# A change to a kernel

A Trainium2 kernel in raw Bass. Each change is traced through the code before it is run; then its result is given, and at the end why.

## The inputs

From the reference program:

~~~python
kernel_name = 'mk_adaln_d1_jaxref_r4_bd0e4c'
~~~

The reference program's inputs, by name, type and shape:

~~~text
L0_attn_hidden_states: float32 [4, 1024, 256]
L0_attn_Wq: float32 [256, 256]
L0_attn_Wk: float32 [256, 256]
L0_attn_Wv: float32 [256, 256]
L0_attn_Wg: float32 [256, 256]
L0_attn_Wo: float32 [256, 256]
L0_attn_lepe_w: float32 [256, 1, 5]
L0_attn_lepe_b: float32 [256]
L0_ffn_router_weight: float32 [32, 256]
L0_ffn_e_score_bias: float32 [32]
L0_ffn_gate_up_proj: float32 [32, 256, 256]
L0_ffn_down_proj: float32 [32, 256, 128]
L0_ffn_shared_gate_w: float32 [256, 256]
L0_ffn_shared_up_w: float32 [256, 256]
L0_ffn_shared_down_w: float32 [256, 256]
L0_c: float32 [4, 256]
L0_wmod: float32 [256, 1536]
~~~

## The kernel

This version passes the check below. Parts that the changes do not touch are left out, as marked.

~~~python
from contextlib import ExitStack
import numpy as np
import concourse.bass as bass
from concourse import mybir
F32 = mybir.dt.float32
I32 = mybir.dt.int32
U32 = mybir.dt.uint32
ALU = mybir.AluOpType
ACT = mybir.ActivationFunctionType
AX_X = mybir.AxisListType.X
PE, DVE = mybir.EngineType.PE, mybir.EngineType.DVE
P = 128
B, S, D = 4, 1024, 256
H, DK = 8, 32
HW = DK // 2
C = D // P
HC = H // C
VW = P + 2
TILES = S // P
HALF = 512
HALVES = S // HALF
TPH = HALF // P
PAIRS = TILES // 2
T = B * S
NT = T // P
TAPS = 5
PAD = TAPS // 2
E, I, TOPK = 32, 128, 6
WCOLS = C * 2 * I + D
DOWN = C * 2 * I
MOD = 6 * D
EPS = 1e-5
GATE_MIN = 0.25
NORM_MIN = 1e-12
SENTINEL, MARK = -3e38, -2e38
RSQRT_SEED = float(0x5F3759DF)
ROW = D + E + 1
REGION = T + P
BLOCKS = T * TOPK // P + E
SUMS = 3
OUT_ROWS = T + P
BUF = 8
SUM_OF = [u % SUMS for u in range(BUF)]
ADDS = [SUM_OF.count(i) for i in range(SUMS)]
NTH_ADD = [SUM_OF[:u].count(SUM_OF[u]) for u in range(BUF)]
ROUNDS = BLOCKS // BUF
LAPS = 2
UNROLL = LAPS * BUF
PART = TPH
PARTS = NT // PART
ORDER = [0, 1, PARTS - 2, PARTS - 1] + list(range(2, PARTS - 2))
BEFORE = 7
LINKS = 58
def adaln_block_kernel(nc, x, w_q, w_k, w_v, w_g, w_o, lepe_w, lepe_b, w_router, e_bias, w_experts,
                       w_sg, w_su, w_sd, c_t, w_mod, rope_dim, consts, rank_consts, out):
    ctx = ExitStack()
    with ctx:
        def sb(name, shape, dt=F32):
            return ctx.enter_context(nc.sbuf_tensor(name, shape, dt))
        def psum(name, shape):
            return ctx.enter_context(nc.psum_tensor(name, shape, F32))
        def sem(name):
            return ctx.enter_context(nc.semaphore(name))
        rows = nc.dram_tensor("expert_rows", ((E + 1) * REGION, ROW), F32, kind="Internal").ap()
        h2_cols = nc.dram_tensor("h2_cols", (PARTS - 2, P, C, HALF), F32, kind="Internal").ap()
        sums = [nc.dram_tensor(f"expert_sums{i}", (OUT_ROWS, D), F32, kind="Internal").ap() for i in range(SUMS)]
        ps_narrow = psum("ps_narrow", [P, 2, 512])
        ps_wide = psum("ps_wide", [P, 2, 2, 512])
        ps_kv = psum("ps_kv", [P, C, 512])
# ... lines 70 to 72 left out
        ident = cst[:, 0:P]
# ... lines 74 to 78 left out
        before = rcst[:, 0:P]
        ones = rcst[:, P:2 * P]
        base1 = rcst[:, 2 * P:2 * P + E]
        tok0 = rcst[:, 2 * P + E:2 * P + E + TILES]
        block_no = rcst[0:E, 2 * P + E + TILES:2 * P + E + TILES + BLOCKS]
        pad_no = rcst[:, 2 * P + E + TILES + BLOCKS:2 * P + E + TILES + BLOCKS + 1]
        pad_row = sb("pad_row", [P, ROW])
        seen = sb("seen", [P, TILES + 1, E])
        ecol = sb("ecol", [E, 4])
        ecol_i = sb("ecol_i", [E, 2], I32)
        after_blk = sb("after_blk", [E, BLOCKS])
        tab_f = sb("tab_f", [1, 3, BLOCKS])
        table = sb("table", [1, 2, BLOCKS], I32)
        pad_f = sb("pad_f", [1, E])
        pad_at = sb("pad_at", [1, E], I32)
        ARENA = 37500
        arena = sb("arena", [P, ARENA])
        at = [0]
        def take(*shape, overlay=None, rows_=P):
            n = int(np.prod(shape))
            o = at[0] if overlay is None else overlay
            if overlay is None:
                at[0] += n
            assert o + n <= ARENA, (o, n)
            v = arena[0:rows_, o:o + n]
            if len(shape) == 2:
                v = v.rearrange("p (a b) -> p a b", a=shape[0])
            if len(shape) == 3:
                v = v.rearrange("p (a b c) -> p a b c", a=shape[0], b=shape[1])
            return v
        wall = take(E, WCOLS)
        wall_end = at[0]
        at[0] = 0
        fin = [[take(PART, D) for _ in range(SUMS)] for _ in range(PARTS)]
        assert at[0] <= wall_end
        at[0] = 0
        wq = take(C, D)
# ... lines 116 to 122 left out
        EARLY = at[0] // WCOLS
# ... lines 124 to 151 left out
        at[0] = max(at[0], wall_end)
# ... lines 153 to 155 left out
        yb = take(BUF, D, overlay=h2t_at)
        h2_at = at[0]
        h2 = take(TILES, D)
        wgu = take(4, DOWN, overlay=h2_at)
        hrow_at = at[0]
        hrow = take(TILES, ROW)
        xb = take(BUF, ROW, overlay=hrow_at)
# ... lines 163 to 172 left out
        rs_y = take(TILES)
        rs_t = take(TILES)
        mx = take(TILES)
        logit = take(TILES, E)
        prob = take(TILES, E)
        psm = take(TILES)
        score = take(TILES, E + 2)
        left = take(TILES, E + 2)
        top8 = take(TILES, 8)
        comb = take(TILES, E)
        mask = take(TILES, E)
        slot8 = take(TILES, 8)
        tok = take(TILES)
        routing_end, at[0] = at[0], routing_at
        xbt = take(2, C * P)
        hsil = take(2, P)
        hmid = take(2, P)
        at[0] = max(at[0], routing_end)
        wsg = take(C, D)
        wsu = take(C, D)
        wsd = take(C, D)
# ... lines 194 to 197 left out
        LATE = -(-C * HALF // WCOLS)
        mid = [own, take(C, HALF, overlay=(E - LATE) * WCOLS)] + (at_rows + [own]) * 2
        slot_i = sb("slot_i", [P, TILES, 8], U32)
        spare_v, spare_a, spare_p = sb("spare_v", [P, 1]), sb("spare_a", [P, 4]), sb("spare_p", [P, 2])
        s_zero = sem("s_sums_zeroed")
        s_held, s_spare = sem("s_gpsimd_held"), sem("s_spare_zeroed")
        dest = sb("dest", [P, BUF], U32)
        s_w_mod, s_w_proj, s_w = sem("s_modulation_in"), sem("s_projections_in"), sem("s_weights_in")
# ... lines 206 to 209 left out
        s_wall = sem("s_experts_in")
# ... lines 211 to 215 left out
        s_pad_row = sem("s_pad_row")
# ... lines 217 to 248 left out
        s_table = sem("s_table")
        s_xb = [sem(f"s_block_in{i}") for i in range(BUF)]
        s_xbt, s_xbc = sem("s_block_transposed"), sem("s_block_copied")
        s_wgu = sem("s_block_weights_copied")
        s_gu, s_hs, s_hm = sem("s_gate_up"), sem("s_silu"), sem("s_mid")
        s_y, s_yc = sem("s_down"), sem("s_down_weighted")
        s_dest = sem("s_dest")
        s_put = [sem(f"s_added_to_sum{i}") for i in range(SUMS)]
        s_fin = [sem(f"s_outputs_in{i}") for i in range(PARTS)]
        s_pair, s_res = sem("s_pair_added"), sem("s_result")
        block = ctx.enter_context(nc.Block())
        x_v = x.rearrange("b (t p) d -> b p t d", p=P)
        out_v = out.rearrange("b (t p) d -> p (b t) d", p=P)
        GATES = 2 * D
        MOD_LOADS = [(ct, c_t), (wmod[:, :, 0:GATES], w_mod[:, :, 0:GATES])]
        PROJ_LOADS = [(cst[:], consts), (wq, w_q), (wk, w_k), (rdim, rope_dim), (wv, w_v), (wg, w_g),
                      (wmod[:, :, GATES:], w_mod[:, :, GATES:])]
        LOADS = [(rcst[:], rank_consts), (wo, w_o), (lw, lepe_w), (lb, lepe_b), (wr, w_router), (ebias, e_bias)]
        SHARED_LOADS = [(wsg, w_sg), (wsu, w_su), (wsd, w_sd)]
        WAIT_MOD, WAIT_PROJ, WAIT_W = 16 * len(MOD_LOADS), 16 * len(PROJ_LOADS), 16 * len(LOADS)
        def rounds(engine, body):
            body(0, True, False, True)
            with engine.Fori(1, B - 1) as b:
                body(b, True, True, True)
            body(B - 1, True, True, False)
            body(B, False, True, False)
        def expert_of(engine, j):
            return nc.values_load(table[0:1, 0, bass.ds(j, 1)], engines=(engine,), min_val=0, max_val=E - 1,
                                  skip_runtime_bounds_check_because="the table's experts are kept under E when it is made")
        @block.sync
        def _(sp):
# ... lines 280 to 290 left out
            def keep_h2(b):
                sp.wait_ge(s_h2t, (b + 1) * PAIRS)
                for hf in range(HALVES):
                    sp.dma_start(h2_cols[b * HALVES + hf], h2t[:, :, hf * HALF:(hf + 1) * HALF]).then_inc(s_stored, 16)
            for i in range(SUMS):
                sp.dma_start(sums[i].rearrange("(t p) d -> p t d", p=P),
                             pad_row[:, None, 0:D].to_broadcast([P, OUT_ROWS // P, D])).then_inc(s_zero, 16)
            for dst, src in SHARED_LOADS:
                sp.dma_start(dst, src).then_inc(s_shared_in, 16)
            def load_h2(i):
                sp.dma_start(shared_in[i], h2_cols[ORDER[i]]).then_inc(s_h2p[i], 16)
# ... lines 302 to 329 left out
            def load_blocks(g, first_round):
                for u in range(BUF):
                    j = g * BUF + u
                    at_row = sp.value_load(table[0:1, 1, bass.ds(j, 1)], min_val=0, max_val=E * REGION)
                    if not first_round:
                        sp.wait_ge(s_yc, j - BUF + 1)
                    sp.dma_start(xb[:, u, :], rows[bass.ds(at_row, P), :]).then_inc(s_xb[u], 16)
            load_blocks(0, True)
            sp.wait_ge(s_su, 6)
            load_h2(7)
            with sp.Fori(1, ROUNDS) as g:
                load_blocks(g, False)
            for i in range(SUMS):
                sp.wait_ge(s_put[i], 16 * ADDS[i] * ROUNDS)
            sp.wait_ge(s_y, BLOCKS)
            for n in range(PARTS):
                first = ORDER[n] * PART * P
                for k in range(SUMS):
                    sp.dma_start(fin[n][k], sums[k][first:first + PART * P, :].rearrange(
                        "(t p) d -> p t d", p=P)).then_inc(s_fin[n], 16)
        @block.gpsimd
        def _(pool):
            def hold(n):
                pool.wait_ge(s_held, n + 1)
                nc.gpsimd.tensor_tensor(spare_p[:, 0:1], spare_p[:, 1:2], spare_p[:, 1:2], ALU.add).then_inc(s_held, 1)
            nc.gpsimd.memset(spare_p[:], 0.0).then_inc(s_held, 1)
            with pool.Fori(0, B) as b:
                pool.wait_ge(s_slot, b + 2)
                pool.wait_ge(s_hrow, b + 2)
                hold(2 * b)
                for t in range(TILES):
                    for k in range(TOPK):
                        nc.gpsimd.indirect_dma_start(rows, bass.IndirectOffsetOnAxis(ap=slot_i[:, t, k:k + 1], axis=0),
                                                     hrow[:, t, :], None, bounds_check=E * REGION - 1,
                                                     oob_is_err=True).then_inc(s_scat, 16)
                pool.wait_ge(s_scat, (b + 1) * (16 * TILES * TOPK))
                hold(2 * b + 1)
            pool.wait_ge(s_zero, 16 * SUMS)
            def add_blocks(g, first_round):
                for u in range(BUF):
                    j = g * BUF + u
                    pool.wait_ge(s_dest, j + 1)
                    pool.wait_ge(s_yc, j + 1)
                    to = SUM_OF[u]
                    if not (first_round and NTH_ADD[u] == 0):
                        pool.wait_ge(s_put[to], 16 * ADDS[to] * g + 16 * NTH_ADD[u])
                    hold(j + 2 * B)
                    nc.gpsimd.indirect_dma_start(sums[to], bass.IndirectOffsetOnAxis(ap=dest[:, u:u + 1], axis=0),
                                                 yb[:, u, :], None, bounds_check=OUT_ROWS - 1, oob_is_err=True,
                                                 compute_op=ALU.add).then_inc(s_put[to], 16)
            add_blocks(0, True)
            with pool.Fori(1, ROUNDS) as g:
                add_blocks(g, False)
            for n in range(PARTS):
                pool.wait_ge(s_fin[n], 16 * SUMS)
                nc.gpsimd.tensor_tensor(fin[n][1], fin[n][1], fin[n][2], ALU.add).then_inc(s_pair, 1)
        @block.scalar
        def _(act):
            act.wait_ge(s_spare, 1)
            act.wait_ge(s_w_mod, WAIT_MOD)
            nc.scalar.activation(sc, ct, ACT.Silu).then_inc(s_cond, 1)
            def alone(n):
                nc.scalar.copy(spare_a[:, n:n + 1], spare_a[:, 3:4])
# ... lines 393 to 408 left out
            def shared_silu(i):
                act.wait_ge(s_sg, i + 1)
                if i == 2:
                    act.wait_ge(s_hrow, B + 1)
                if i >= 4:
                    act.wait_ge(s_sd, i - 3 if i > 4 else 1)
                nc.scalar.activation(mid[i], ps_wide[:, 0], ACT.Silu).then_inc(s_sgs, 1)
# ... lines 416 to 418 left out
                def copy_h1(b, p):
                    act.wait_ge(s_tr, b * PAIRS + p + 1)
                    for c in range(C):
                        last = nc.scalar.activation(h1t[:, c, p * 2 * P:(p + 1) * 2 * P],
                                                    ps_narrow[:, p % 2, c * 2 * P:(c + 1) * 2 * P], ACT.Identity,
                                                    bias=mod_bcol[:, c:c + 1], scale=mod_bcol[:, C + c:C + c + 1])
                    last.then_inc(s_h1, 1)
                def copy_kv(p):
                    act.wait_ge(s_kvt, b * PAIRS + p + 1)
                    nc.scalar.copy(k_sb[:, 2 * p:2 * p + 2, :], ps_wide[:, p % 2, 0].rearrange("p (t d) -> p t d", d=D))
                    nc.scalar.copy(v_sb[:, 2 * p:2 * p + 2, :, 0:P],
                                   ps_wide[:, p % 2, 1].rearrange("p (t c n) -> p t c n", c=C, n=P)).then_inc(s_kvc, 1)
                def copy_vt(hf, slot):
                    act.wait_ge(s_vp, b * HALVES + hf + 1)
                    for c in range(C):
                        last = nc.scalar.activation(vt[:, c, PAD + hf * HALF:PAD + (hf + 1) * HALF], ps_wide[:, slot, c],
                                                    ACT.Identity, accum_out=vsum_h[:, c, hf:hf + 1])
                    last.then_inc(s_vt, 1)
                def copy_g(hf, slot):
                    act.wait_ge(s_gp, b * HALVES + hf + 1)
                    nc.scalar.copy(gt[:, :, hf * HALF:(hf + 1) * HALF], ps_wide[:, slot]).then_inc(s_g, 1)
# ... lines 440 to 470 left out
                def copy_rows():
                    act.wait_ge(s_held, 2 * b - 1)
                    nc.scalar.copy(hrow[:, :, 0:D], h2).then_inc(s_hrow, 1)
                def exponentials():
                    act.wait_ge(s_lgm, b)
                    nc.scalar.activation(prob, logit, ACT.Exp).then_inc(s_exp, 1)
# ... lines 477 to 505 left out
            def copy_block(j, u, early):
                act.wait_ge(s_xbt, j + 1)
                if not early:
                    act.wait_ge(s_gu, j - 1)
                nc.scalar.copy(xbt[:, u % 2, :], ps_narrow[:, u % 2, 0:C * P]).then_inc(s_xbc, 1)
            def silu(j, u, early):
                act.wait_ge(s_gu, j + 1)
                if not early:
                    act.wait_ge(s_hm, j - 1)
                nc.scalar.activation(hsil[:, u % 2, :], ps_wide[:, 0, u % 2, 0:P], ACT.Silu).then_inc(s_hs, 1)
            def steps(g, first, last):
                for u in range(UNROLL):
                    j = g * UNROLL + u
                    if not (last and u == UNROLL - 1):
                        copy_block(j + 1, u + 1, first and u == 0)
                    silu(j, u, first and u < 2)
            G = BLOCKS // UNROLL
            copy_block(0, 0, True)
            steps(0, True, False)
            with act.Fori(1, G - 1) as g:
                steps(g, False, False)
            steps(G - 1, False, True)
            def put_out(n):
                act.wait_ge(s_res, n + 1)
                tiles = slice(ORDER[n] * PART, (ORDER[n] + 1) * PART)
                act.dma_start(out_v[:, tiles, :], x2[:, tiles, :]).then_inc(s_out, 16)
# ... lines 532 to 537 left out
        def _(pe):
# ... lines 539 to 547 left out
            def mod_rows(b):
                if b:
                    pe.wait_ge(s_mod_row, b)
                else:
                    pe.wait_ge(s_cond_spread, 1)
                for n in range(2):
                    for c in range(C):
                        last = mm(ps_kv[:, n], sc_b[:, c * B + b, :], wmod[:, c, GATES + n * HALF:GATES + (n + 1) * HALF],
                                  start=(c == 0), stop=(c == C - 1))
                last.then_inc(s_mod_sums, 1)
            def shared(w, i, slot, done):
                for m in range(C):
                    for c in range(C):
                        last = mm(ps_wide[:, slot, m], w[:, c, m * P:(m + 1) * P], shared_in[i][:, c, :],
                                  start=(c == 0), stop=(c == C - 1))
                last.then_inc(done, 1)
            def shared_gate(i):
                if i not in (2, 3):
                    pe.wait_ge(s_h2p[i], 16)
                if i:
                    pe.wait_ge(s_sgs, i)
                else:
                    pe.wait_ge(s_shared_in, 16 * len(SHARED_LOADS))
                    pe.wait_ge(s_x2, B * HALVES - 1)
                shared(wsg, i, 0, s_sg)
            def shared_up(i):
                if i:
                    pe.wait_ge(s_sm, i)
                else:
                    pe.wait_ge(s_x2, B * HALVES)
                shared(wsu, i, 1, s_su)
# ... lines 579 to 588 left out
                def turn(src, ready, done, first, p):
                    pe.wait_ge(ready, first + p + 1)
                    for i in range(2):
                        for c in range(C):
                            last = nc.tensor.transpose(ps_narrow[:, p % 2, c * 2 * P + i * P:c * 2 * P + (i + 1) * P],
                                                       src[:, 2 * p + i, c * P:(c + 1) * P], ident)
                    last.then_inc(done, 1)
# ... lines 596 to 604 left out
                def project(w, rhs, hf, slot, done):
                    for m in range(C):
                        for c in range(C):
                            last = mm(ps_wide[:, slot, m], w[:, c, m * P:(m + 1) * P], rhs[:, c, hf * HALF:(hf + 1) * HALF],
                                      start=(c == 0), stop=(c == C - 1))
                    last.then_inc(done, 1)
                def project_out(hf):
                    for i in range(TPH):
                        t = hf * TPH + i
                        for c in range(C):
                            last = mm(ps_wide[:, hf, i // 2, (i % 2) * D:(i % 2 + 1) * D], num[:, hf, c, i * P:(i + 1) * P],
                                      wo_g[:, c, :], start=(c == 0), stop=(c == C - 1))
                    last.then_inc(s_wo, 1)
                def rank():
                    pe.wait_ge(s_mask, b)
                    mm(ps_narrow[:, 1, 0:TILES * E], before, mask, start=True, stop=False)
                    mm(ps_narrow[:, 1, 0:TILES * E], ones, seen[:, 0:TILES, :], start=False, stop=True).then_inc(s_rank, 1)
# ... lines 622 to 712 left out
                    def numerators(hf):
                        for m in range(C):
                            last = mm(ps_kv[:, m] if hf else ps_wide[:, 1, m], kvm[:, m, :],
                                      qt[:, m, hf * HALF:(hf + 1) * HALF], start=True, stop=True)
                        last.then_inc(s_num, 1)
                    def broadcast(hf):
                        for m in range(C):
                            last = mm(ps_wide[:, hf, m], head_rows[:, m * P:(m + 1) * P],
                                      rden_x[:, hf * TPH:(hf + 1) * TPH, :], start=True, stop=True)
                        last.then_inc(s_rdb, 1)
# ... lines 723 to 737 left out
                def turn_next(p):
                    if p == 1 and back:
                        pe.wait_ge(s_taken, b + 1)
                    if p >= 2:
                        pe.wait_ge(s_h1, (b + 1) * PAIRS + p - 1)
                    turn(xhat, s_xhat, s_tr, (b + 1) * PAIRS, p)
# ... lines 744 to 773 left out
            def turn_block(j, n, u, early):
                pe.wait_ge(s_xb[u], (n + 1) * 16)
                if not early:
                    pe.wait_ge(s_xbc, j - 1)
                for c in range(C):
                    last = nc.tensor.transpose(ps_narrow[:, u % 2, c * P:(c + 1) * P], xb[:, u, c * P:(c + 1) * P], ident)
                last.then_inc(s_xbt, 1)
            def gate_up(j, u, early):
                pe.wait_ge(s_xbc, j + 1)
                pe.wait_ge(s_wgu, j + 1)
                if not early:
                    pe.wait_ge(s_hm, j - 1)
                for half in range(2):
                    for c in range(C):
                        first = c * 2 * I + half * I
                        last = mm(ps_wide[:, 0, u % 2, half * P:(half + 1) * P], wgu[:, u % 4, first:first + I],
                                  xbt[:, u % 2, c * P:(c + 1) * P], start=(c == 0), stop=(c == C - 1))
                last.then_inc(s_gu, 1)
            def down(j, e, u, early):
                pe.wait_ge(s_hm, j + 1)
                if not early:
                    pe.wait_ge(s_yc, j - 1)
                mm(ps_wide[:, 1, u % 2, 0:D], hmid[:, u % 2, :], wall[:, bass.ds(e, 1), DOWN:DOWN + D],
                   start=True, stop=True).then_inc(s_y, 1)
            def steps(g, first, last):
                for u in range(UNROLL):
                    j = g * UNROLL + u
                    if not (last and u == UNROLL - 1):
                        turn_block(j + 1, g * LAPS + (u + 1) // BUF, (u + 1) % BUF, first and u == 0)
                    gate_up(j, u, first and u < 2)
                    if not (first and u < 1):
                        down(j - 1, expert_of(PE, j - 1), (u - 1) % BUF, first and u < 3)
            G = BLOCKS // UNROLL
            turn_block(0, 0, 0, True)
            steps(0, True, False)
            with pe.Fori(1, G - 1) as g:
                steps(g, False, False)
            steps(G - 1, False, True)
            down(BLOCKS - 1, expert_of(PE, BLOCKS - 1), BUF - 1, False)
            pe.wait_ge(s_yc, BLOCKS)
            shared_gate(BEFORE)
            shared_up(BEFORE)
# ... lines 816 to 822 left out
        def _(dve):
            v = nc.vector
            linked = [0, 0]
            def link(ins):
                ins.then_inc(s_link, 1)
                linked[1] += 1
                dve.wait_ge(s_link, linked[0] + linked[1])
            def alone():
                v.memset(spare_v[:], 0.0)
# ... lines 832 to 839 left out
            def first_norm(b):
                for t in range(TILES):
                    last = v.tensor_scalar(xhat[:, t:t + 1, :], x2[:, bass.ds(b * TILES + t, 1), :], neg_mean[0][:, t:t + 1],
                                           rs_y[:, t:t + 1], ALU.add, ALU.mult)
                    if t % 2:
                        last.then_inc(s_xhat, 1)
                v.tensor_copy(mod_bcol[:, :, None], mod_col[:, :, bass.ds(b, 1)]).then_inc(s_bcol, 1)
            v.memset(spare_a[:], 0.0).then_inc(s_spare, 1)
            link(v.memset(pad_row[:], 0.0))
            v.memset(seen[:, 0, :], 0.0)
            v.memset(score[:, :, E:E + 2], SENTINEL).then_inc(s_slot, 1)
            v.memset(rden, 0.0).then_inc(s_taken, 1)
            v.memset(vt[:, :, 0:PAD], 0.0)
            v.memset(vt[:, :, PAD + S:PAD + S + PAD], 0.0)
# ... lines 854 to 860 left out
                                 1.0, None, ALU.add))
            first_norm(0)
            dve.wait_ge(s_w, WAIT_W)
            v.tensor_copy(pad_row[:, D + E:ROW], pad_no).then_inc(s_pad_row, 1)
            v.tensor_copy(tok, tok0)
            dve.wait_ge(s_w_proj, WAIT_PROJ)
            def mod_rows(b):
                dve.wait_ge(s_mod_sums, b + 2)
                for i in (0, 3):
                    src = ps_kv[:, i // 2, (i % 2) * D:(i % 2 + 1) * D]
                    size, sign = gate_tmp[:, 0, :], gate_tmp[:, 1, :]
                    link(v.tensor_copy(sign, src))
                    link(v.scalar_tensor_tensor(size, sign, -1.0, sign, ALU.mult, ALU.max))
                    v.tensor_scalar(size, size, GATE_MIN, None, ALU.max)
                    link(v.tensor_scalar(sign, sign, 0.0, 2.0, ALU.is_ge, ALU.mult))
                    link(v.scalar_tensor_tensor(mod_row[:, b, i, :], sign, -1.0, size, ALU.add, ALU.mult))
                v.tensor_copy(mod_row[:, b, 1, :], ps_kv[:, 0, D:2 * D])
                v.tensor_scalar(mod_row[:, b, 2, :], ps_kv[:, 1, 0:D], 1.0, None, ALU.add).then_inc(s_mod_row, 1)
            def gate_of(n):
                return mod_row[:, n * PART // TILES, 3:4, :].to_broadcast([P, PART, D])
            def shared_mid(i):
                dve.wait_ge(s_sgs, i + 1)
                dve.wait_ge(s_su, i + 1)
                v.tensor_tensor(mid[i], mid[i], ps_wide[:, 1], ALU.mult).then_inc(s_sm, 1)
            def shared_add(i):
                dve.wait_ge(s_sd, i + 1)
                by_tile = ps_kv[:].rearrange("p a (t d) -> p (a t) d", d=D)
                part = x2[:, ORDER[i] * PART:(ORDER[i] + 1) * PART, :]
                link(v.tensor_tensor(by_tile, by_tile, gate_of(ORDER[i]), ALU.mult))
                v.tensor_tensor(part, part, by_tile, ALU.add).then_inc(s_sx, 1)
            def body(b, front, back, follows):
# ... lines 892 to 913 left out
                def add_o(hf):
                    dve.wait_ge(s_wo, b * HALVES + hf + 1)
                    part = x2[:, bass.ds(b * TILES + hf * TPH, TPH), :]
                    v.tensor_tensor(part, part, ps_wide[:, hf].rearrange("p a (t d) -> p (a t) d", d=D), ALU.add).then_inc(s_x2, 1)
                def softmax():
                    dve.wait_ge(s_lg, b)
                    lg = ps_narrow[:, 0, 0:TILES * E].rearrange("p (t e) -> p t e", e=E)
                    link(v.tensor_reduce(mx, lg, AX_X, ALU.max))
                    v.tensor_tensor(logit, lg, mx[:, :, None].to_broadcast(wide), ALU.subtract).then_inc(s_lgm, 1)
# ... lines 923 to 943 left out
                def take_ranks():
                    dve.wait_ge(s_rank, b)
                    v.tensor_tensor(comb, ps_narrow[:, 1, 0:TILES * E].rearrange("p (t e) -> p t e", e=E),
                                    base1[:, None, :].to_broadcast(wide), ALU.add).then_inc(s_taken, 1)
                    dve.wait_ge(s_taken, b + 1)
                    link(v.tensor_tensor(comb, comb, mask, ALU.mult))
                def slots():
# ... lines 951 to 958 left out
                    link(v.tensor_scalar(psm, psm, NORM_MIN, None, ALU.max))
                    link(v.reciprocal(psm, psm))
                    v.tensor_tensor(hrow[:, :, D:D + E], comb, psm[:, :, None].to_broadcast(wide), ALU.mult)
                    link(v.tensor_copy(hrow[:, :, D + E:ROW], tok[:, :, None]))
                    v.tensor_scalar(tok, tok, float(S), None, ALU.add).then_inc(s_slot, 1)
                def center():
                    for t in range(TILES):
                        last = v.scalar_tensor_tensor(h2[:, t:t + 1, :], x2[:, bass.ds(a * TILES + t, 1), :],
                                                      neg_mean[1][:, t:t + 1], mod_row[:, bass.ds(a, 1), 2, :], ALU.add, ALU.mult)
                    link(last)
                def modulate():
                    for t in range(TILES):
                        last = v.scalar_tensor_tensor(h2[:, t:t + 1, :], h2[:, t:t + 1, :], rs_y[:, t:t + 1],
                                                      mod_row[:, bass.ds(a, 1), 1, :], ALU.mult, ALU.add)
                        if t % 2:
                            last.then_inc(s_h2, 1)
# ... lines 975 to 1014 left out
                def norm_next():
                    inverse_roots(0, b + 1)
                    dve.wait_ge(s_qk, b * 4 + 4)
                    first_norm(b + 1)
# ... lines 1019 to 1095 left out
            link(v.scalar_tensor_tensor(tab_f[:, 2, :], f_e, float(REGION), tab_f[:, 1, :], ALU.mult, ALU.add))
            v.tensor_scalar(table[:, 1, :], tab_f[:, 2, :], float(E * REGION), None, ALU.min).then_inc(s_table, 1)
            dve.wait_ge(s_table, 2)
            def places(j, n, u):
                dve.wait_ge(s_xb[u], (n + 1) * 16)
                if not (isinstance(n, int) and n == 0):
                    to = SUM_OF[u]
                    dve.wait_ge(s_put[to], 16 * ADDS[to] * (n - 1) + 16 * (NTH_ADD[u] + 1))
                v.tensor_copy(dest[:, u:u + 1], xb[:, u, D + E:ROW]).then_inc(s_dest, 1)
            def copy_weights(j, e, u, early):
                if not early:
                    dve.wait_ge(s_gu, j - 3)
                v.tensor_copy(wgu[:, u % 4:u % 4 + 1, :], wall[:, bass.ds(e, 1), 0:DOWN]).then_inc(s_wgu, 1)
            def middle(j, u, early):
                dve.wait_ge(s_hs, j + 1)
                if not early:
                    dve.wait_ge(s_y, j - 1)
                v.tensor_tensor(hmid[:, u % 2, :], hsil[:, u % 2, :], ps_wide[:, 0, u % 2, P:2 * P], ALU.mult).then_inc(s_hm, 1)
            def weigh(j, e, u):
                dve.wait_ge(s_y, j + 1)
                v.tensor_scalar(yb[:, u, :], ps_wide[:, 1, u % 2, 0:D], xb[:, u, bass.ds(e + D, 1)], None,
                                ALU.mult).then_inc(s_yc, 1)
            def steps(g, first, last):
                expert = {}
                for u in range(UNROLL):
                    j = g * UNROLL + u
                    if not (last and u >= UNROLL - 2):
                        expert[u + 2] = expert_of(DVE, j + 2)
                        copy_weights(j + 2, expert[u + 2], u + 2, first and u < 2)
                    middle(j, u % BUF, first and u < 2)
                    if u < 3 and not (first and u < 1) and u - 1 not in expert:
                        expert[u - 1] = expert_of(DVE, j - 1)
                    if not (first and u < 1):
                        weigh(j - 1, expert[u - 1], (u - 1) % BUF)
                    if not (last and u == UNROLL - 1):
                        places(j + 1, g * LAPS + (u + 1) // BUF, (u + 1) % BUF)
            G = BLOCKS // UNROLL
            shared_add(1)
            for i in range(2, BEFORE):
                shared_mid(i)
                if i == BEFORE - 1:
                    dve.wait_ge(s_wall, 16 * E)
                    for j in range(2):
                        copy_weights(j, expert_of(DVE, j), j, True)
                shared_add(i)
            places(0, 0, 0)
            steps(0, True, False)
            with dve.Fori(1, G - 1) as g:
                steps(g, False, False)
            steps(G - 1, False, True)
            weigh(BLOCKS - 1, expert_of(DVE, BLOCKS - 1), BUF - 1)
            def finish(n):
                dve.wait_ge(s_fin[n], 16 * SUMS)
                f = fin[n]
                part = x2[:, ORDER[n] * PART:(ORDER[n] + 1) * PART, :]
                dve.wait_ge(s_pair, n + 1)
                link(v.tensor_tensor(f[0], f[0], f[1], ALU.add))
                link(v.tensor_tensor(f[0], f[0], gate_of(ORDER[n]), ALU.mult))
                dve.wait_ge(s_sx, n + 1)
                v.tensor_tensor(part, part, f[0], ALU.add).then_inc(s_res, 1)
            for n in range(PARTS):
                i = BEFORE + n
# ... lines 1158 to 1162 left out
def kernel(**inputs):
    import concourse.bacc as bacc
    from concourse.bass_utils import run_bass_kernel_spmd
    def get(name):
        return np.asarray(inputs[name])
    def columns(w):
        return np.ascontiguousarray(w.T.reshape(-1, P, w.shape[0]).transpose(1, 0, 2))
    def by_feature(a):
        return np.ascontiguousarray(a.reshape(C, P, -1).transpose(1, 0, 2))
# ... lines 1172 to 1178 left out
    rope_dim = np.ascontiguousarray(np.tile(cos_sin.transpose(2, 0, 1), (H, 1, 1)))
# ... lines 1180 to 1210 left out
    args = [nc.dram_tensor(name, a.shape, mybir.dt.from_np(a.dtype), kind="ExternalInput").ap() for name, a in arrays.items()]
    out = nc.dram_tensor("out", (B, S, D), F32, kind="ExternalOutput").ap()
# ... lines 1213 to 1216 left out
~~~

## The check

Each version is built for the chip and then run in the instruction-level simulator with its race detector on. The run must end, and the outputs must be finite and agree with the reference within bounds. A version can fail by a data race, a semaphore race, a deadlock, NaN or inf, wrong values, a read of memory that it has not written, or a refusal by the build. The simulator fills memory that was never written with NaN and refuses most reads of bytes that still belong to an earlier tile. The race detector takes semaphore waits and drains, with what follows from them, as order. Queue order serves between TensorE's matmuls and transposes, except in the row-tile case below; on another engine it does not order a compute instruction's write after an earlier compute instruction's read, whatever the distance. It also counts as data races, when nothing orders them, two engines on one PSUM bank and 32-partition quadrant, reads included; two matmuls from different row tiles of one tiling mode into one bank and quadrant; and two Pool instructions in which different Q7 cores both read or both write the same 16 partitions, the cores being counted from each operand's start partition. A wait on an engine's compute instruction covers its earlier compute instructions. Most reads of SBUF or PSUM bytes last written under another tensor's name are refused, padding included.

## Change 1, to the kernel above

~~~diff
--- before.py
+++ after.py
@@ -34,23 +34,22 @@
 NORM_MIN = 1e-12
 SENTINEL, MARK = -3e38, -2e38
 RSQRT_SEED = float(0x5F3759DF)
-ROW = D + E + 1
+ROW = D + 2 * E
 REGION = T + P
 BLOCKS = T * TOPK // P + E
-SUMS = 3
-OUT_ROWS = T + P
+OUT_ROWS = TOPK * T + P
 BUF = 8
-SUM_OF = [u % SUMS for u in range(BUF)]
-ADDS = [SUM_OF.count(i) for i in range(SUMS)]
-NTH_ADD = [SUM_OF[:u].count(SUM_OF[u]) for u in range(BUF)]
+SHIFTS = [1, 2, 4, 8, 16]
+LEAD = SHIFTS[-1]
 ROUNDS = BLOCKS // BUF
+FIN = 4
 LAPS = 2
 UNROLL = LAPS * BUF
 PART = TPH
 PARTS = NT // PART
 ORDER = [0, 1, PARTS - 2, PARTS - 1] + list(range(2, PARTS - 2))
 BEFORE = 7
-LINKS = 58
+LINKS = 63
 def adaln_block_kernel(nc, x, w_q, w_k, w_v, w_g, w_o, lepe_w, lepe_b, w_router, e_bias, w_experts,
                        w_sg, w_su, w_sd, c_t, w_mod, rope_dim, consts, rank_consts, out):
     ctx = ExitStack()
@@ -63,7 +62,7 @@
             return ctx.enter_context(nc.semaphore(name))
         rows = nc.dram_tensor("expert_rows", ((E + 1) * REGION, ROW), F32, kind="Internal").ap()
         h2_cols = nc.dram_tensor("h2_cols", (PARTS - 2, P, C, HALF), F32, kind="Internal").ap()
-        sums = [nc.dram_tensor(f"expert_sums{i}", (OUT_ROWS, D), F32, kind="Internal").ap() for i in range(SUMS)]
+        outs = nc.dram_tensor("expert_outs", (OUT_ROWS, D), F32, kind="Internal").ap()
         ps_narrow = psum("ps_narrow", [P, 2, 512])
         ps_wide = psum("ps_wide", [P, 2, 2, 512])
         ps_kv = psum("ps_kv", [P, C, 512])
@@ -86,12 +85,10 @@
         seen = sb("seen", [P, TILES + 1, E])
         ecol = sb("ecol", [E, 4])
         ecol_i = sb("ecol_i", [E, 2], I32)
-        after_blk = sb("after_blk", [E, BLOCKS])
-        tab_f = sb("tab_f", [1, 3, BLOCKS])
         table = sb("table", [1, 2, BLOCKS], I32)
         pad_f = sb("pad_f", [1, E])
         pad_at = sb("pad_at", [1, E], I32)
-        ARENA = 37500
+        ARENA = 38620
         arena = sb("arena", [P, ARENA])
         at = [0]
         def take(*shape, overlay=None, rows_=P):
@@ -109,7 +106,7 @@
         wall = take(E, WCOLS)
         wall_end = at[0]
         at[0] = 0
-        fin = [[take(PART, D) for _ in range(SUMS)] for _ in range(PARTS)]
+        fin = [[take(PART, D) for _ in range(TOPK)] for _ in range(FIN)]
         assert at[0] <= wall_end
         at[0] = 0
         wq = take(C, D)
@@ -156,7 +153,6 @@
         yb = take(BUF, D, overlay=h2t_at)
         h2_at = at[0]
         h2 = take(TILES, D)
-        wgu = take(4, DOWN, overlay=h2_at)
         hrow_at = at[0]
         hrow = take(TILES, ROW)
         xb = take(BUF, ROW, overlay=hrow_at)
@@ -173,6 +169,7 @@
         rs_y = take(TILES)
         rs_t = take(TILES)
         mx = take(TILES)
+        logit_at = at[0]
         logit = take(TILES, E)
         prob = take(TILES, E)
         psm = take(TILES)
@@ -180,13 +177,18 @@
         left = take(TILES, E + 2)
         top8 = take(TILES, 8)
         comb = take(TILES, E)
-        mask = take(TILES, E)
+        counted = [take(TILES, LEAD + E) for _ in range(3)]
+        mask = counted[0][:, :, LEAD:]
         slot8 = take(TILES, 8)
         tok = take(TILES)
+        tab_f = take(3, BLOCKS, overlay=logit_at, rows_=1)
+        after_blk = take(BLOCKS, overlay=logit_at + 3 * BLOCKS, rows_=E)
+        assert logit_at + 4 * BLOCKS <= at[0]
         routing_end, at[0] = at[0], routing_at
         xbt = take(2, C * P)
         hsil = take(2, P)
         hmid = take(2, P)
+        hmid_t = take(2, P)
         at[0] = max(at[0], routing_end)
         wsg = take(C, D)
         wsu = take(C, D)
@@ -199,7 +201,6 @@
         mid = [own, take(C, HALF, overlay=(E - LATE) * WCOLS)] + (at_rows + [own]) * 2
         slot_i = sb("slot_i", [P, TILES, 8], U32)
         spare_v, spare_a, spare_p = sb("spare_v", [P, 1]), sb("spare_a", [P, 4]), sb("spare_p", [P, 2])
-        s_zero = sem("s_sums_zeroed")
         s_held, s_spare = sem("s_gpsimd_held"), sem("s_spare_zeroed")
         dest = sb("dest", [P, BUF], U32)
         s_w_mod, s_w_proj, s_w = sem("s_modulation_in"), sem("s_projections_in"), sem("s_weights_in")
@@ -249,11 +250,11 @@
         s_table = sem("s_table")
         s_xb = [sem(f"s_block_in{i}") for i in range(BUF)]
         s_xbt, s_xbc = sem("s_block_transposed"), sem("s_block_copied")
-        s_wgu = sem("s_block_weights_copied")
         s_gu, s_hs, s_hm = sem("s_gate_up"), sem("s_silu"), sem("s_mid")
-        s_y, s_yc = sem("s_down"), sem("s_down_weighted")
+        s_ht, s_htc = sem("s_mid_turned"), sem("s_mid_turned_copied")
+        s_y, s_yc = sem("s_down"), sem("s_down_copied")
         s_dest = sem("s_dest")
-        s_put = [sem(f"s_added_to_sum{i}") for i in range(SUMS)]
+        s_put = [sem(f"s_outputs_put{i}") for i in range(BUF)]
         s_fin = [sem(f"s_outputs_in{i}") for i in range(PARTS)]
         s_pair, s_res = sem("s_pair_added"), sem("s_result")
         block = ctx.enter_context(nc.Block())
@@ -292,9 +293,6 @@
                 sp.wait_ge(s_h2t, (b + 1) * PAIRS)
                 for hf in range(HALVES):
                     sp.dma_start(h2_cols[b * HALVES + hf], h2t[:, :, hf * HALF:(hf + 1) * HALF]).then_inc(s_stored, 16)
-            for i in range(SUMS):
-                sp.dma_start(sums[i].rearrange("(t p) d -> p t d", p=P),
-                             pad_row[:, None, 0:D].to_broadcast([P, OUT_ROWS // P, D])).then_inc(s_zero, 16)
             for dst, src in SHARED_LOADS:
                 sp.dma_start(dst, src).then_inc(s_shared_in, 16)
             def load_h2(i):
@@ -332,20 +330,22 @@
                     j = g * BUF + u
                     at_row = sp.value_load(table[0:1, 1, bass.ds(j, 1)], min_val=0, max_val=E * REGION)
                     if not first_round:
-                        sp.wait_ge(s_yc, j - BUF + 1)
+                        sp.wait_ge(s_dest, j - BUF + 1)
                     sp.dma_start(xb[:, u, :], rows[bass.ds(at_row, P), :]).then_inc(s_xb[u], 16)
             load_blocks(0, True)
             sp.wait_ge(s_su, 6)
             load_h2(7)
             with sp.Fori(1, ROUNDS) as g:
                 load_blocks(g, False)
-            for i in range(SUMS):
-                sp.wait_ge(s_put[i], 16 * ADDS[i] * ROUNDS)
+            for u in range(BUF):
+                sp.wait_ge(s_put[u], 16 * ROUNDS)
             sp.wait_ge(s_y, BLOCKS)
             for n in range(PARTS):
+                if n >= FIN:
+                    sp.wait_ge(s_res, n - FIN + 1)
                 first = ORDER[n] * PART * P
-                for k in range(SUMS):
-                    sp.dma_start(fin[n][k], sums[k][first:first + PART * P, :].rearrange(
+                for k in range(TOPK):
+                    sp.dma_start(fin[n % FIN][k], outs[k * T + first:k * T + first + PART * P, :].rearrange(
                         "(t p) d -> p t d", p=P)).then_inc(s_fin[n], 16)
         @block.gpsimd
         def _(pool):
@@ -364,25 +364,17 @@
                                                      oob_is_err=True).then_inc(s_scat, 16)
                 pool.wait_ge(s_scat, (b + 1) * (16 * TILES * TOPK))
                 hold(2 * b + 1)
-            pool.wait_ge(s_zero, 16 * SUMS)
-            def add_blocks(g, first_round):
-                for u in range(BUF):
-                    j = g * BUF + u
-                    pool.wait_ge(s_dest, j + 1)
-                    pool.wait_ge(s_yc, j + 1)
-                    to = SUM_OF[u]
-                    if not (first_round and NTH_ADD[u] == 0):
-                        pool.wait_ge(s_put[to], 16 * ADDS[to] * g + 16 * NTH_ADD[u])
-                    hold(j + 2 * B)
-                    nc.gpsimd.indirect_dma_start(sums[to], bass.IndirectOffsetOnAxis(ap=dest[:, u:u + 1], axis=0),
-                                                 yb[:, u, :], None, bounds_check=OUT_ROWS - 1, oob_is_err=True,
-                                                 compute_op=ALU.add).then_inc(s_put[to], 16)
-            add_blocks(0, True)
-            with pool.Fori(1, ROUNDS) as g:
-                add_blocks(g, False)
+            for j in range(BLOCKS):
+                u = j % BUF
+                pool.wait_ge(s_dest, j + 1)
+                pool.wait_ge(s_yc, j + 1)
+                nc.gpsimd.indirect_dma_start(outs, bass.IndirectOffsetOnAxis(ap=dest[:, u:u + 1], axis=0),
+                                             yb[:, u, :], None, bounds_check=OUT_ROWS - 1,
+                                             oob_is_err=True).then_inc(s_put[u], 16)
             for n in range(PARTS):
-                pool.wait_ge(s_fin[n], 16 * SUMS)
-                nc.gpsimd.tensor_tensor(fin[n][1], fin[n][1], fin[n][2], ALU.add).then_inc(s_pair, 1)
+                f = fin[n % FIN]
+                pool.wait_ge(s_fin[n], 16 * TOPK)
+                nc.gpsimd.tensor_tensor(f[4], f[4], f[5], ALU.add).then_inc(s_pair, 1)
         @block.scalar
         def _(act):
             act.wait_ge(s_spare, 1)
@@ -513,18 +505,27 @@
                 if not early:
                     act.wait_ge(s_hm, j - 1)
                 nc.scalar.activation(hsil[:, u % 2, :], ps_wide[:, 0, u % 2, 0:P], ACT.Silu).then_inc(s_hs, 1)
+            def copy_down(j, n, u):
+                act.wait_ge(s_y, j + 1)
+                if not (isinstance(n, int) and n == 0):
+                    act.wait_ge(s_put[u % BUF], n * 16)
+                nc.scalar.copy(yb[:, u % BUF, :], ps_wide[:, 1, u % 2, 0:D]).then_inc(s_yc, 1)
             def steps(g, first, last):
                 for u in range(UNROLL):
                     j = g * UNROLL + u
                     if not (last and u == UNROLL - 1):
                         copy_block(j + 1, u + 1, first and u == 0)
                     silu(j, u, first and u < 2)
+                    if not (first and u < 2):
+                        copy_down(j - 2, g * LAPS + (u - 2) // BUF, (u - 2) % UNROLL)
             G = BLOCKS // UNROLL
             copy_block(0, 0, True)
             steps(0, True, False)
             with act.Fori(1, G - 1) as g:
                 steps(g, False, False)
             steps(G - 1, False, True)
+            for j in (BLOCKS - 2, BLOCKS - 1):
+                copy_down(j, ROUNDS - 1, j)
             def put_out(n):
                 act.wait_ge(s_res, n + 1)
                 tiles = slice(ORDER[n] * PART, (ORDER[n] + 1) * PART)
@@ -778,38 +779,51 @@
                 for c in range(C):
                     last = nc.tensor.transpose(ps_narrow[:, u % 2, c * P:(c + 1) * P], xb[:, u, c * P:(c + 1) * P], ident)
                 last.then_inc(s_xbt, 1)
-            def gate_up(j, u, early):
+            def gate_up(j, e, u, early):
                 pe.wait_ge(s_xbc, j + 1)
-                pe.wait_ge(s_wgu, j + 1)
                 if not early:
                     pe.wait_ge(s_hm, j - 1)
-                for half in range(2):
-                    for c in range(C):
-                        first = c * 2 * I + half * I
-                        last = mm(ps_wide[:, 0, u % 2, half * P:(half + 1) * P], wgu[:, u % 4, first:first + I],
-                                  xbt[:, u % 2, c * P:(c + 1) * P], start=(c == 0), stop=(c == C - 1))
+                for c in range(C):
+                    last = mm(ps_wide[:, 0, u % 2, 0:2 * I], xbt[:, u % 2, c * P:(c + 1) * P],
+                              wall[:, bass.ds(e, 1), c * 2 * I:(c + 1) * 2 * I], start=(c == 0), stop=(c == C - 1))
                 last.then_inc(s_gu, 1)
-            def down(j, e, u, early):
+            def turn_mid(j, u, early):
                 pe.wait_ge(s_hm, j + 1)
                 if not early:
+                    pe.wait_ge(s_htc, j - 1)
+                nc.tensor.transpose(ps_narrow[:, u % 2, C * P:C * P + P], hmid[:, u % 2, :], ident).then_inc(s_ht, 1)
+            def down(j, e, u, early):
+                pe.wait_ge(s_htc, j + 1)
+                if not early:
                     pe.wait_ge(s_yc, j - 1)
-                mm(ps_wide[:, 1, u % 2, 0:D], hmid[:, u % 2, :], wall[:, bass.ds(e, 1), DOWN:DOWN + D],
+                mm(ps_wide[:, 1, u % 2, 0:D], hmid_t[:, u % 2, :], wall[:, bass.ds(e, 1), DOWN:DOWN + D],
                    start=True, stop=True).then_inc(s_y, 1)
             def steps(g, first, last):
+                expert = {0: expert_of(PE, g * UNROLL)}
+                if not first:
+                    expert[-2] = expert_of(PE, g * UNROLL - 2)
+                    expert[-1] = expert_of(PE, g * UNROLL - 1)
                 for u in range(UNROLL):
                     j = g * UNROLL + u
                     if not (last and u == UNROLL - 1):
                         turn_block(j + 1, g * LAPS + (u + 1) // BUF, (u + 1) % BUF, first and u == 0)
-                    gate_up(j, u, first and u < 2)
+                    gate_up(j, expert[u], u, first and u < 2)
+                    if u < UNROLL - 1:
+                        expert[u + 1] = expert_of(PE, j + 1)
                     if not (first and u < 1):
-                        down(j - 1, expert_of(PE, j - 1), (u - 1) % BUF, first and u < 3)
+                        turn_mid(j - 1, (u - 1) % 2, first and u < 3)
+                    if not (first and u < 2):
+                        down(j - 2, expert[u - 2], u, first and u < 4)
+                return expert
             G = BLOCKS // UNROLL
             turn_block(0, 0, 0, True)
             steps(0, True, False)
             with pe.Fori(1, G - 1) as g:
                 steps(g, False, False)
-            steps(G - 1, False, True)
-            down(BLOCKS - 1, expert_of(PE, BLOCKS - 1), BUF - 1, False)
+            expert = steps(G - 1, False, True)
+            turn_mid(BLOCKS - 1, (BLOCKS - 1) % 2, False)
+            for u in (UNROLL - 2, UNROLL - 1):
+                down(BLOCKS - UNROLL + u, expert[u], u, False)
             pe.wait_ge(s_yc, BLOCKS)
             shared_gate(BEFORE)
             shared_up(BEFORE)
@@ -847,6 +861,8 @@
             v.memset(spare_a[:], 0.0).then_inc(s_spare, 1)
             link(v.memset(pad_row[:], 0.0))
             v.memset(seen[:, 0, :], 0.0)
+            for m in counted:
+                v.memset(m[:, :, 0:LEAD], 0.0)
             v.memset(score[:, :, E:E + 2], SENTINEL).then_inc(s_slot, 1)
             v.memset(rden, 0.0).then_inc(s_taken, 1)
             v.memset(vt[:, :, 0:PAD], 0.0)
@@ -861,8 +877,9 @@
                                  1.0, None, ALU.add))
             first_norm(0)
             dve.wait_ge(s_w, WAIT_W)
-            v.tensor_copy(pad_row[:, D + E:ROW], pad_no).then_inc(s_pad_row, 1)
-            v.tensor_copy(tok, tok0)
+            v.tensor_scalar(pad_row[:, D + E:ROW], pad_no.to_broadcast([P, E]), float(OUT_ROWS - P - T), None,
+                            ALU.add).then_inc(s_pad_row, 1)
+            v.tensor_scalar(tok, tok0, -float(T), None, ALU.add)
             dve.wait_ge(s_w_proj, WAIT_PROJ)
             def mod_rows(b):
                 dve.wait_ge(s_mod_sums, b + 2)
@@ -959,7 +976,11 @@
                     link(v.tensor_scalar(psm, psm, NORM_MIN, None, ALU.max))
                     link(v.reciprocal(psm, psm))
                     v.tensor_tensor(hrow[:, :, D:D + E], comb, psm[:, :, None].to_broadcast(wide), ALU.mult)
-                    link(v.tensor_copy(hrow[:, :, D + E:ROW], tok[:, :, None]))
+                    for n, shift in enumerate(SHIFTS):
+                        src, dst = counted[(n + 1) % 2 + 1 if n else 0], counted[n % 2 + 1]
+                        link(v.tensor_tensor(dst[:, :, LEAD:], src[:, :, LEAD:], src[:, :, LEAD - shift:LEAD - shift + E], ALU.add))
+                    link(v.scalar_tensor_tensor(hrow[:, :, D + E:ROW], dst[:, :, LEAD:], float(T),
+                                                tok[:, :, None].to_broadcast(wide), ALU.mult, ALU.add))
                     v.tensor_scalar(tok, tok, float(S), None, ALU.add).then_inc(s_slot, 1)
                 def center():
                     for t in range(TILES):
@@ -1096,60 +1117,48 @@
             link(v.scalar_tensor_tensor(tab_f[:, 2, :], f_e, float(REGION), tab_f[:, 1, :], ALU.mult, ALU.add))
             v.tensor_scalar(table[:, 1, :], tab_f[:, 2, :], float(E * REGION), None, ALU.min).then_inc(s_table, 1)
             dve.wait_ge(s_table, 2)
-            def places(j, n, u):
-                dve.wait_ge(s_xb[u], (n + 1) * 16)
-                if not (isinstance(n, int) and n == 0):
-                    to = SUM_OF[u]
-                    dve.wait_ge(s_put[to], 16 * ADDS[to] * (n - 1) + 16 * (NTH_ADD[u] + 1))
-                v.tensor_copy(dest[:, u:u + 1], xb[:, u, D + E:ROW]).then_inc(s_dest, 1)
-            def copy_weights(j, e, u, early):
-                if not early:
-                    dve.wait_ge(s_gu, j - 3)
-                v.tensor_copy(wgu[:, u % 4:u % 4 + 1, :], wall[:, bass.ds(e, 1), 0:DOWN]).then_inc(s_wgu, 1)
-            def middle(j, u, early):
+            def middle(j, e, u, early):
                 dve.wait_ge(s_hs, j + 1)
                 if not early:
+                    dve.wait_ge(s_ht, j - 1)
+                v.scalar_tensor_tensor(hmid[:, u % 2, :], hsil[:, u % 2, :], xb[:, u % BUF, bass.ds(e + D, 1)],
+                                       ps_wide[:, 0, u % 2, P:2 * P], ALU.mult, ALU.mult).then_inc(s_hm, 1)
+            def places(j, e, n, u):
+                if not (isinstance(n, int) and n == 0):
+                    dve.wait_ge(s_put[u % BUF], n * 16)
+                v.tensor_copy(dest[:, u % BUF:u % BUF + 1], xb[:, u % BUF, bass.ds(e + D + E, 1)]).then_inc(s_dest, 1)
+            def copy_turned(j, u, early):
+                dve.wait_ge(s_ht, j + 1)
+                if not early:
                     dve.wait_ge(s_y, j - 1)
-                v.tensor_tensor(hmid[:, u % 2, :], hsil[:, u % 2, :], ps_wide[:, 0, u % 2, P:2 * P], ALU.mult).then_inc(s_hm, 1)
-            def weigh(j, e, u):
-                dve.wait_ge(s_y, j + 1)
-                v.tensor_scalar(yb[:, u, :], ps_wide[:, 1, u % 2, 0:D], xb[:, u, bass.ds(e + D, 1)], None,
-                                ALU.mult).then_inc(s_yc, 1)
+                v.tensor_copy(hmid_t[:, u % 2, :], ps_narrow[:, u % 2, C * P:C * P + P]).then_inc(s_htc, 1)
             def steps(g, first, last):
-                expert = {}
                 for u in range(UNROLL):
                     j = g * UNROLL + u
-                    if not (last and u >= UNROLL - 2):
-                        expert[u + 2] = expert_of(DVE, j + 2)
-                        copy_weights(j + 2, expert[u + 2], u + 2, first and u < 2)
-                    middle(j, u % BUF, first and u < 2)
-                    if u < 3 and not (first and u < 1) and u - 1 not in expert:
-                        expert[u - 1] = expert_of(DVE, j - 1)
+                    e = expert_of(DVE, j)
+                    middle(j, e, u, first and u < 2)
+                    places(j, e, g * LAPS + u // BUF, u)
                     if not (first and u < 1):
-                        weigh(j - 1, expert[u - 1], (u - 1) % BUF)
-                    if not (last and u == UNROLL - 1):
-                        places(j + 1, g * LAPS + (u + 1) // BUF, (u + 1) % BUF)
+                        copy_turned(j - 1, (u - 1) % 2, first and u < 3)
             G = BLOCKS // UNROLL
             shared_add(1)
             for i in range(2, BEFORE):
                 shared_mid(i)
-                if i == BEFORE - 1:
-                    dve.wait_ge(s_wall, 16 * E)
-                    for j in range(2):
-                        copy_weights(j, expert_of(DVE, j), j, True)
                 shared_add(i)
-            places(0, 0, 0)
             steps(0, True, False)
             with dve.Fori(1, G - 1) as g:
                 steps(g, False, False)
             steps(G - 1, False, True)
-            weigh(BLOCKS - 1, expert_of(DVE, BLOCKS - 1), BUF - 1)
+            copy_turned(BLOCKS - 1, (BLOCKS - 1) % 2, False)
             def finish(n):
-                dve.wait_ge(s_fin[n], 16 * SUMS)
-                f = fin[n]
+                dve.wait_ge(s_fin[n], 16 * TOPK)
+                f = fin[n % FIN]
                 part = x2[:, ORDER[n] * PART:(ORDER[n] + 1) * PART, :]
+                v.tensor_tensor(f[0], f[0], f[1], ALU.add)
+                link(v.tensor_tensor(f[2], f[2], f[3], ALU.add))
+                link(v.tensor_tensor(f[0], f[0], f[2], ALU.add))
                 dve.wait_ge(s_pair, n + 1)
-                link(v.tensor_tensor(f[0], f[0], f[1], ALU.add))
+                link(v.tensor_tensor(f[0], f[0], f[4], ALU.add))
                 link(v.tensor_tensor(f[0], f[0], gate_of(ORDER[n]), ALU.mult))
                 dve.wait_ge(s_sx, n + 1)
                 v.tensor_tensor(part, part, f[0], ALU.add).then_inc(s_res, 1)
~~~

### Trace

1. The hunks in order.
- Constants: `ROW` goes from 289 to 320, `OUT_ROWS` to 6T+128 = 24704; `SUMS` goes, while `FIN = 4`, `SHIFTS` and `LEAD = 16` come in.
- DRAM: `sums` becomes `outs`.
- SBUF: `after_blk` and `tab_f` become arena overlays at `logit_at`, `ARENA` grows to 38620, `fin` is 4 x 6 tiles, `wgu` goes, `counted[3]` and `hmid_t` come in.
- Semaphores: `s_zero` and `s_wgu` go, `s_ht` and `s_htc` come in, `s_put` is one per buffer.
- SP: zeroing is dropped, block loads wait on `s_dest`, final loads wait on `s_res`.
- Pool: a static loop of plain scatters, without `hold` and without waits on `s_put`.
- ACT: `copy_down` copies `ps_wide[:, 1]` to `yb`.
- PE: `gate_up` puts tokens on partitions; `turn_mid` writes `ps_narrow` columns 256 to 383; `down` runs two blocks behind.
- DVE: prefix sums in `slots`, and new `middle`, `places`, `copy_turned` and `finish`.

2. Space for `fin`: 4*6*PART*D = 24*4*256 = 24576, and `wall_end` = 32*768 = 24576. `assert at[0] <= wall_end` holds with equality. The arena grows by 1120 floats (4480 bytes) while the removed tensors free 896 + 2688 bytes, so the net is +896 bytes; the total cannot be formed because allocations are left out.

3. Does every row of `outs` that is read get written? The shifts 1, 2, 4, 8, 16 make an inclusive prefix sum over 32 experts, and the first 16 columns of each `counted` tile are zeroed by the memset. A chosen expert's count is 1 to 6. With `tok` starting at `tok0 - T`, count*T + tok is (count-1)*T + token, so the six choices land in the six strips. `scalar_tensor_tensor(hrow[:, :, D + E:ROW], ...)` has only SBUF inputs starting at partition 0, so it is legal. The values stay below 2^24 and so are exact.

4. Ping-pong in the prefix sum: n=0 reads tile 0 and writes 1; n=1 reads `counted[(2) % 2 + 1]` = 1 and writes 2; n=2 reads `counted[(3) % 2 + 1]` = 2 and writes 1; the last, n=4, writes 1, which `dst` names. Each one is linked.

5. The `xb` slot: SP reloads after `s_dest >= j - 7`. `places` is DVE's last read of the slot, and PE's transposes precede it through `s_xbt`, `s_xbc`, `s_gu`, `s_hs`. For j=8 the value is 1, which is block 0's place. The moved wait holds.

6. `yb` and `dest`: `copy_down` and `places` wait `s_put[u] >= 16n`. For j=8, n=1, that is put 0 complete. Put 8 itself needs `s_dest >= 9` and `s_yc >= 9`, so no later increment can meet the wait early. `finish` and reload: n=4 waits `s_res >= 1`, which is finish 0, and finish 0 waited for Pool through `s_pair`.

7. `ps_wide[:, 0, u % 2]`: one bank per parity. Silu reads it, then `middle` reads after `s_hs`, then gate_up(j+2) waits `s_hm >= j+1`. That is ordered. `middle` takes one tensor from SBUF, one from PSUM and an SBUF pointer scalar, which is allowed. `ps_wide[:, 1, u % 2]` is written by `down`, read by `copy_down`, and rewritten after `s_yc >= j-1`, which is also ordered.

8. `ps_narrow`: the tensor is [P, 2, 512] in F32, so each middle index is exactly one 2 KiB bank. `turn_block` uses columns 0 to 255 of bank u%2, and the new `turn_mid` uses `ps_narrow[:, u % 2, C * P:C * P + P]`, columns 256 to 383 of the same bank. Disjoint columns do not help: the Trainium skill's PSUM page says two engines touching one bank and quadrant at once collide whether or not the bytes differ. Is ACT's `copy_block` read ordered against `turn_mid` in that bank?

9. First trip. At u=1 PE does turn_block(2) into bank 0, gate_up(1), then `turn_mid(j - 1, (u - 1) % 2, ...)` = turn_mid(0) into bank 0. ACT's order is copy_block(0), copy_block(1), silu(0), copy_block(2), silu(1). copy_block(2) reads bank 0 after `s_xbt >= 3`.

10. What turn_mid(0) waits on: `s_hm >= 1` directly, and `early` is true, so there is no `s_htc` wait. `s_hm = 1` comes from middle(0), which waits `s_hs >= 1`, that is silu(0). Silu(0) precedes copy_block(2) on ACT, so its completion says nothing about that copy. gate_up(1) before it waits `s_xbc >= 2`, covering copies 0 and 1. Copy 2 would make `s_xbc` 3, and that is first asked for by gate_up(2), after turn_mid(0). So ACT's read of bank 0 by copy_block(2) and PE's write by turn_mid(0) are unordered, on all four quadrants.

11. Middle trip, j=20, u=4: turn_block(21) writes bank 1, gate_up(20) waits `s_xbc >= 21` (copy 20) and `s_hm >= 19`, turn_mid(19) waits `s_hm >= 20` and `s_htc >= 18`. copy_block(21), which reads bank 1, needs `s_xbc >= 22` to be known done. No wait covers it, so the overlap recurs in nearly every step.

12. DVE side: copy_turned(0) reads bank 0 after `s_ht >= 1`, which follows turn_mid(0) only. Against copy_block(2) on ACT it is also unordered, giving two engines reading one bank. Could ACT be held back the other way? copy_block(2) waits `s_xbt >= 3` and `s_gu >= 1`, neither of which comes after turn_mid(0). So no order exists in either direction.

13. Remaining place: padding rows. `pad_no` plus 5T seems meant to address rows from 6T on, though its values are left out. Unused tail blocks all read the same pad region and then scatter to the same rows of `outs`, while Pool has no wait between puts of different buffers. Those writes also look unordered in DRAM; nobody reads them. This comes much later than step 9.

14. Weighing: values, space and most handshakes trace correctly. The earliest fault is the PSUM bank shared by `turn_block`/`copy_block` and `turn_mid`/`copy_turned`, unordered from the second expert step on any schedule. The pad rows are a second, later candidate of the same kind. The forecast is a data race on `ps_narrow`.

Verdict before the run: it fails with a data race (chance of passing: 6 in 100).

### Result

The version failed with a data race.

~~~text
PsumBankConflict: PSUM bank conflict (core 0): PE WRITE(ps_narrow) and the earlier Activation READ(ps_narrow) both use PSUM bank 0, partitions 0-31, and nothing orders them: the earlier instruction is Activation instruction #296 and engine PE is only synchronized with Activation instructions through #295.
Prior Instruction I-2782 : ACT TensorCopy wait:S[s_gate_up]>=1 out=[dt.float32@arena_set+31296:[[38620, 128], [1, 256]]] in=[dt.float32@ps_narrow_set:[[1024, 128], [1, 256]]]  update:S[s_block_copied]++1
Current Instruction I-4190 :  PE Matmult wait:S[s_mid]>=1 out=[dt.float32@ps_narrow_set+256:[[1024, 128], [1, 128]]] in=[dt.float32@cst_set:[[524, 128], [1, 128]], dt.float32@arena_set+32064:[[38620, 128], [1, 128]]] start_tensor_calc=True stop_tensor_calc=True is_transpose=True tile_size=(128, 128) tile_position=(0, 0)  update:S[s_mid_turned]++1
~~~

## Trying a fix

Step 10 found it: I-2782 is `copy_block(2)` reading bank 0 and I-4190 is `turn_mid(0)`, whose wait on `s_mid` reaches ACT #295 but not #296. The turned blocks need banks that ACT does not read; `ps_kv` has two, idle between shared_add(6) and the last shared expert pass.

~~~diff
--- before.py
+++ after.py
@@ -792,5 +792,5 @@
                 if not early:
                     pe.wait_ge(s_htc, j - 1)
-                nc.tensor.transpose(ps_narrow[:, u % 2, C * P:C * P + P], hmid[:, u % 2, :], ident).then_inc(s_ht, 1)
+                nc.tensor.transpose(ps_kv[:, u % 2, 0:P], hmid[:, u % 2, :], ident).then_inc(s_ht, 1)
             def down(j, e, u, early):
                 pe.wait_ge(s_htc, j + 1)
@@ -1132,5 +1132,5 @@
                 if not early:
                     dve.wait_ge(s_y, j - 1)
-                v.tensor_copy(hmid_t[:, u % 2, :], ps_narrow[:, u % 2, C * P:C * P + P]).then_inc(s_htc, 1)
+                v.tensor_copy(hmid_t[:, u % 2, :], ps_kv[:, u % 2, 0:P]).then_inc(s_htc, 1)
             def steps(g, first, last):
                 for u in range(UNROLL):
~~~

The first `turn_mid` waits for `s_hm`, which follows shared_add(6) on DVE; later ones wait for `s_htc` before reusing a bank. After the loop `s_yc` at BLOCKS covers the last `copy_turned`. PSUM use does not grow. The main risk is the hidden one of step 13: padding rows of `outs` are written by scatters from different buffers with nothing between them. Left-out users of `ps_kv` are a smaller risk. Chance of passing: 62 in 100.

The patched version failed with a data race.

~~~text
RaceCondition: Single-core race (core 0)
WRITE(expert_outs) without proper synchronization with prior op WRITE(expert_outs) that updates s_outputs_put1 to 16, but this WRITE only waited on s_outputs_put1 >= 0. Both are SDMA packets (numbered per (queue, engine) ring, over the whole run, in the order their producers registered them): prior is packet #193 on SWDGE queue 0 (qPoolDynamic) engine 15; current is packet #194 on SWDGE queue 0 (qPoolDynamic) engine 4: different SDMA engines of one queue, and nothing but a waited semaphore orders packets across engines. Remedy: wait the earlier DMA's semaphore before issuing the later one, or  [cut]
[cut]
~~~

### A second try, on top of the first

The `ps_narrow` conflict is gone, and the DRAM race of step 13, which it hid, now shows. The scatters over `rows` number 4*8*6 = 192; at one packet per ring each, counted from 0, #193 is put 1, as `s_outputs_put1` confirms, and #194 is put 2. They run on engines 15 and 4, which no queue order joins. Real choices have distinct rows, so a shared row is likely padding: `pad_row` gives each expert the same 128 destinations. The old loop waited on `s_put[to]` between adds to one sum; change 1 dropped every such wait for the single `outs`. The message is cut. A repair must complete each put before the next starts. Unused tail blocks also share all their rows, so a wait on the preceding put covers every case, by chaining.

~~~diff
--- before.py
+++ after.py
@@ -369,4 +369,6 @@
                 pool.wait_ge(s_dest, j + 1)
                 pool.wait_ge(s_yc, j + 1)
+                if j:
+                    pool.wait_ge(s_put[(j - 1) % BUF], 16 * ((j - 1) // BUF + 1))
                 nc.gpsimd.indirect_dma_start(outs, bass.IndirectOffsetOnAxis(ap=dest[:, u:u + 1], axis=0),
                                              yb[:, u, :], None, bounds_check=OUT_ROWS - 1,
~~~

Put 2 now waits for `s_put[1]` at 16, and each put for its predecessor, so all writes to `outs` are ordered. The count is exact: put j-1 is number (j-1)//BUF + 1 on its semaphore, and the next on it comes eight puts later. No cycle arises, since put j-1 was already issued. A fault at the first loop trip or in the final sums could still be hidden. Chance of passing: 80 in 100.

The patched version passed the check.

The pass confirms both moves together on this check; the patched version was not run on a chip. The `ps_kv` move cures the bank fault. The chained wait cures the write race but adds more order than needed: it also holds puts that share no row, so any two puts lose their overlap, where the old loop chained only the adds to one sum. The try's "A repair must complete each put before the next starts" is too strict: only puts that write a common row need an order. The printed part of the message names the two puts but no row, so that the shared rows are padding is an inference, and it rests on the left-out `pad_no`.

## Why change 1 failed

The deciding rule, one engine per bank and quadrant at a time, is in the check's text and the Trainium skill's PSUM page, which measured collisions even at disjoint columns. In the earlier passing kernel, the expert loop's only writer of these banks was `turn_block`, guarded by `pe.wait_ge(s_xbc, j - 1)`.

The second fault has its own rule. Queue order does not order two DMA writes, whether they run on different engines or in one ring; a wait on the first one's semaphore before the second is issued does. The old loop had such a wait within each sum.

If ACT and PE overlap in the bank on a chip, harm follows; not run. If the padding rows start at 6T, as the left-out `pad_no` seems to place them, the final loads do not read them, and which write lands last there would not change the output.

The trace in hindsight. The forecast was right. Steps 8 to 10 decided the first failure, and step 13 foresaw the second: the run after the first patch stopped on two writes of `expert_outs`.

Step 12 is false: copy_turned(0) against copy_block(2) "is also unordered". On DVE, middle(1) comes first and waits `s_hs >= 2`; silu(1) follows copy_block(2) on ACT, so the read is ordered.

Step 2 is false: "the net is +896 bytes". `pad_row` also grows by 31 floats, 124 bytes, so the listed tensors net +1020.

Step 13 is false in "This comes much later than step 9": the second message stops at puts 1 and 2, near the start of the expert loop and not in the unused tail blocks.

Step 3 leans on the left-out `tok0`, and step 13 on the left-out `pad_no`. The patched version passed once both faults were closed, so neither the space nor the row arithmetic failed in it.

To carry over. When a change places a new PE result in spare columns of a PSUM bank, check that it is ordered, in one direction or the other, against every other engine's read or write in the same bank and quadrant, not only in its own columns. When it drops waits between scatters, check that no two of them write the same row with nothing else to order them, filler rows included.
